# A change to a kernel

A Trainium2 kernel in raw Bass. Each change is traced through the code before it is run; then its result is given, and at the end why.

## The inputs

From the reference program:

~~~python
kernel_name = 'mk_seq_preln_d1_jaxref_r8_62a4be'
~~~

The reference program's inputs, by name, type and shape:

~~~text
L0_attn_hidden_states: float32 [8, 512, 128]
L0_attn_Wq: float32 [128, 1024]
L0_attn_Wk: float32 [128, 1024]
L0_attn_Wv: float32 [128, 1024]
L0_attn_Wo: float32 [1024, 128]
L0_attn_rel_bias: float32 [32, 16]
L0_ffn_keys: float32 [16, 128]
L0_ffn_w1: float32 [16, 512, 128]
L0_ffn_b1: float32 [16, 512]
L0_ffn_w2: float32 [16, 128, 512]
L0_ffn_b2: float32 [16, 128]
L0_ffn_rw: float32 [16, 128]
L0_ffn_rb: float32 [16]
~~~

## The kernel

This version passes the check below. Parts that the changes do not touch are left out, as marked.

~~~python
from contextlib import ExitStack
import concourse.bass as bass
from concourse import mybir
F32 = mybir.dt.float32
F32R = mybir.dt.float32r
BF16 = mybir.dt.bfloat16
U32 = mybir.dt.uint32
I32 = mybir.dt.int32
ALU = mybir.AluOpType
ACT = mybir.ActivationFunctionType
AX = mybir.AxisListType
P = 128
DH = 64
TC = 4
TOP = 4
EPS = 1e-5
BIG = 3.0e38
def layer_kernel(nc, x, wq, wk, wv, wo, rel_bias, onehot, ident, expert_no, before_tok, region, home_row, pad,
                 block_no, upto, seg_row, par_step, experts, b2, keys_t, rw_t, rb, out):
    T, D = x.shape
    S = TC * P
    NB = T // S
    LAST = NB - 1
    NCH = T // P
    H = wq.shape[1] // DH
    NPR = H // 2
# ... lines 27 to 29 left out
    NBUCKET = rel_bias.shape[0]
    ROLL = 2 * S
    STRIP = S + (TC - 1) * P
    NEAR = 3 * P
    FAR = (STRIP - NEAR) // 2
    VW = 2 * P
    TILES = 2 * TC
    CHUNKS = NPR * TILES
    VISITS = NPR * TC
# ... lines 39 to 42 left out
    UN = 8
# ... lines 44 to 49 left out
    assert EARLY <= ((T - S) * TOP - NE * (BLK - 1)) // BLK
    PEEL = 2 * UN
    LAG = 2
# ... lines 53 to 55 left out
    CH_D = TC // 2
# ... lines 57 to 60 left out
    with ExitStack() as ctx:
        def sb(name, shape, dt=F32, stack=ctx):
            return stack.enter_context(nc.sbuf_tensor(name, shape, dt))
        def sem(name):
            return ctx.enter_context(nc.semaphore(name))
        x_all = sb("x_all", [P, NCH, D])
        idn = sb("idn", [P, P])
# ... lines 68 to 71 left out
        rstd = sb("rstd", [P, 2, TC])
# ... lines 73 to 114 left out
        AHEAD = max(0, NE * EW - (H - 1) * STRIP)
        shared = sb("shared", [P, AHEAD + H * STRIP + PROBS])
        strips = shared[:, AHEAD:AHEAD + H * STRIP].rearrange("p (h m) -> p h m", h=H)
        prob = shared[:, AHEAD + H * STRIP:].rearrange("p (c h s) -> p c h s", c=TC, h=2)
# ... lines 119 to 121 left out
        xnt_hi = sb("xnt_hi", [P, S], F32R, attn)
# ... lines 123 to 130 left out
        nmax = sb("nmax", [P, TILES], stack=attn)
        rsum = sb("rsum", [P, TILES], stack=attn)
        rinv = sb("rinv", [P, TILES], stack=attn)
        turned = sb("turned", [P, 2, TC, TC, 2, BK], stack=attn)
        pt_d = sb("pt_d", [P, 2, TC, TC, 2, BK], stack=attn)
        pt_e = sb("pt_e", [P, 2, TC, 2 * P], stack=attn)
# ... lines 137 to 139 left out
        stage.append(pt_e[:].rearrange("p h j q -> p (h j q)")[:, 0:H * DH])
# ... lines 141 to 145 left out
        roll_dram = nc.dram_tensor("roll_dram", [H, ROLL], F32, kind="Internal").ap()
        pt_dram = nc.dram_tensor("pt_dram", [2, 2, P, TC, TC * 2 * BK], F32, kind="Internal").ap()
        xs_dram = nc.dram_tensor("xs_dram", [NE * REGION + BLK, D + 1], F32, kind="Internal").ap()
        y_dram = nc.dram_tensor("y_dram", [TOP * T, D], F32, kind="Internal").ap()
        y_rows = y_dram.rearrange("(n p k c) d -> n p k c d", p=P, k=TOP, c=TC)
        banks = [ctx.enter_context(nc.psum_tensor(f"bank{n}", [P, 512], F32)) for n in range(8)]
        ps_s, ps_t, ps_a, ps_o = banks[0:4], banks[4:6], banks[6], banks[7]
        ld_x0, ld_x1, ld_x, ld_c, ld_w = sem("ld_x0"), sem("ld_x1"), sem("ld_x"), sem("ld_c"), [sem(f"ld_w{n}") for n in "kqv"]
        ld_wo, roll_st, ld_strip = sem("ld_wo"), sem("roll_st"), [sem(f"ld_strip{g}") for g in range(H // TC)]
        ld_r, one_rdy, bf_rdy = sem("ld_r"), sem("one_rdy"), sem("bf_rdy")
        w_hi_rdy, w_lo_rdy = sem("w_hi_rdy"), sem("w_lo_rdy")
        roll_mm, roll_cp = sem("roll_mm"), sem("roll_cp")
        far_mm, far_cp, far_rdy, far_late = sem("far_mm"), sem("far_cp"), sem("far_rdy"), sem("far_late")
        half_rdy = sem("half_rdy")
        st_rdy, mv_rdy, ve_rdy, rstd_rdy, xn_rdy = (sem(n) for n in ("st_rdy", "mv_rdy", "ve_rdy", "rstd_rdy", "xn_rdy"))
        xt_rdy, xhi_rdy, xlo_rdy = sem("xt_rdy"), sem("xhi_rdy"), sem("xlo_rdy")
        k_rdy, q_rdy, v_rdy = sem("k_rdy"), sem("q_rdy"), sem("v_rdy")
# ... lines 163 to 169 stand in the diff
        st2, mv2, ve2, rstd2, xn2 = (sem(n) for n in ("st2", "mv2", "ve2", "rstd2", "xn2"))
        xt2_rdy, xcp_rdy, l_rdy, lg_rdy, top_rdy, idx_rdy = (sem(n) for n in (
            "xt2_rdy", "xcp_rdy", "l_rdy", "lg_rdy", "top_rdy", "idx_rdy"))
        diff_rdy, idxf_rdy, ev_rdy, es_rdy, ei_rdy, wt_rdy = (sem(n) for n in (
            "diff_rdy", "idxf_rdy", "ev_rdy", "es_rdy", "ei_rdy", "wt_rdy"))
        pick_rdy, mask_rdy, rank_rdy, free_rdy, carry_rdy, sel_rdy, slotf_rdy, slot_rdy = (sem(n) for n in (
            "pick_rdy", "mask_rdy", "rank_rdy", "free_rdy", "carry_rdy", "sel_rdy", "slotf_rdy", "slot_rdy"))
        copy_rdy, sent = sem("copy_rdy"), [sem("sent_even"), sem("sent_odd")]
        ld_ex, tab, at_rdy = sem("ld_ex"), sem("tab"), sem("at_rdy")
        def far_strips(a, first, end):
            return strips[:, first:end, a * (FAR + NEAR):a * (FAR + NEAR) + FAR]
        def far_bias(a, first, end):
            return far_sb[:, a, first:end].unsqueeze(2).broadcast_to([P, end - first, FAR])
        def pair_after(b, i, k):
            return divmod(b * NPR + i + k, NPR)
        def before(b, i, k):
            return divmod(b * NPR + i - k, NPR)
        def score_bank(v, hh):
            return ps_s[(2 * v + hh) % 4]
        def route_bank(n):
            return ps_a if n == LAST else ps_t[1]
        def run_steps(step, drain):
            for b in range(NB):
# ... lines 193 to 195 left out
        def exists(b):
            return b >= 0
        def goes_on(b):
            return b <= LAST
# ... lines 200 to 206 left out
        def route_pe(pe, n, stage_no):
            to = route_bank(n)
            if stage_no == 0:
                pe.wait_ge(xn2, (n + 1) * TC)
                for c in range(TC):
                    mm = pe.transpose(to[:, c * P:(c + 1) * P], copies[:, c, 0, 0:D], idn[:])
                mm.then_inc(xt2_rdy, 1)
            elif stage_no == 1:
                pe.wait_ge(xcp_rdy, n + 1)
                for c in range(TC):
                    mm = pe.matmul(to[:, c * NE:(c + 1) * NE], xt[:, c * P:(c + 1) * P], rk[:], start=True, stop=True)
                mm.then_inc(l_rdy, 1)
            else:
# ... lines 220 to 222 left out
                for c in range(TC):
                    mm = pe.matmul(to[:, (c + 1) * NE:(TC + 1) * NE], ones_bf[:],
                                   mask[:, c:c + 1, :].broadcast_to([P, TC - c, NE]),
                                   start=False, stop=True, skip_group_check=True)
                mm.then_inc(rank_rdy, 1)
        SCATTERS = TC * TOP
        SENT = SCATTERS // 2 * 16
        def route_pool(pool, n, stage_no):
            if stage_no == "rstd":
                if n:
                    for parity in range(2):
                        pool.wait_ge(sent[parity], n * SENT)
                    pool.nop(nofuse=True)
                pool.wait_ge(ve2, n + 1)
                pool.tensor_tensor(rstd[:, 1], var_eps[:, 1], minus_half[:], ALU.pow).then_inc(rstd2, 1)
            elif stage_no == "copy":
                pool.wait_ge(xn2, (n + 1) * TC)
                pool.nop(nofuse=True)
                pool.tensor_copy(copies[:, :, 1, 0:D], copies[:, :, 0, 0:D]).then_inc(copy_rdy, 1)
                pool.tensor_copy(copies[:, :, :, D], home_sb[:, bass.ds(n * TC, TC), 0:2]).then_inc(copy_rdy, 1)
            else:
                k, c = stage_no // TC, stage_no % TC
                if stage_no == 0:
                    pool.wait_ge(copy_rdy, n * 4 + 2)
                    pool.wait_ge(slot_rdy, n + 1)
                    pool.nop(nofuse=True)
                if k >= 2 and c == 0:
                    pool.wait_ge(sent[k % 2], n * SENT + SENT // 2)
                    pool.nop(nofuse=True)
                    pool.tensor_copy(copies[:, :, k % 2, D:D + 1], home_sb[:, bass.ds(n * TC, TC), k:k + 1])\
                        .then_inc(copy_rdy, 1)
                    pool.wait_ge(copy_rdy, n * 4 + k + 1)
                    pool.nop(nofuse=True)
                pool.indirect_dma_start(xs_dram, bass.IndirectOffsetOnAxis(
                    ap=slot[:, c * TOP + k:c * TOP + k + 1], axis=0), copies[:, c, k % 2, :], None).then_inc(sent[k % 2], 16)
        def moments_of(dve, n, q, stage_no, st, mv, ve):
# ... lines 259 to 261 left out
            elif stage_no == 1:
# ... lines 263 to 269 left out
        def normalise(dve, n, q, to, ready, done):
            dve.wait_ge(ready, n + 1)
            for c in range(TC):
                dve.tensor_scalar(to[:, c, :], x_all[:, bass.ds(n * TC + c, 1), :], moments[:, q, c, 0:1],
                                  rstd[:, q, c:c + 1], ALU.subtract, ALU.mult).then_inc(done, 1)
        def route_dve(dve, n, stage_no):
# ... lines 276 to 280 left out
            elif stage_no == 3:
                normalise(dve, n, 1, copies[:, :, 0, 0:D], rstd2, xn2)
            elif stage_no == 4:
# ... lines 284 to 286 left out
            elif stage_no == 5:
# ... lines 288 to 291 left out
            elif stage_no == 6:
# ... lines 293 to 298 left out
            elif stage_no == 7:
                dve.wait_ge(idx_rdy, (n + 1) * TC)
                dve.tensor_copy(idxf[:], idx[:, :, 0:TOP]).then_inc(idxf_rdy, 1)
            elif stage_no == 8:
# ... lines 303 to 305 left out
            elif stage_no == 9:
# ... lines 307 to 309 left out
            elif stage_no == 10:
                dve.wait_ge(ev_rdy, n + 1)
                dve.tensor_reduce(esum[:], ev[:], AX.X, ALU.add).then_inc(es_rdy, 1)
            elif stage_no == 11:
                dve.wait_ge(es_rdy, n + 1)
                dve.reciprocal(einv[:], esum[:]).then_inc(ei_rdy, 1)
            elif stage_no == 12:
# ... lines 317 to 319 left out
            elif stage_no == 13:
# ... lines 321 to 323 left out
            elif stage_no == 14:
# ... lines 325 to 329 left out
            elif stage_no == 15:
# ... lines 331 to 337 left out
        def early_table(dve, stage_no):
# ... lines 339 to 347 left out
            elif stage_no == 1:
# ... lines 349 to 353 left out
                dve.tensor_reduce(ends16[:], cum, AX.X, ALU.add).then_inc(tab, 1)
            elif stage_no == 2:
                dve.wait_ge(tab, 6)
                dve.tensor_tensor(past, blkno_sb[:, 0:EARLY].unsqueeze(2).broadcast_to([1, EARLY, NE]),
                                  ends16[:].unsqueeze(1).broadcast_to([1, EARLY, NE]), ALU.is_ge).then_inc(tab, 1)
            elif stage_no == 3:
                dve.wait_ge(tab, 7)
                dve.tensor_reduce(eob[:], past, AX.X, ALU.add).then_inc(tab, 1)
            elif stage_no == 4:
                dve.wait_ge(tab, 8)
                dve.tensor_scalar(par_at[:, 0:EARLY], eob[:], float(NE - 1), float(EW), ALU.min, ALU.mult).then_inc(at_rdy, 1)
                dve.tensor_tensor(past, past, jump16[:].unsqueeze(1).broadcast_to([1, EARLY, NE]), ALU.mult).then_inc(tab, 1)
            else:
                dve.wait_ge(tab, 9)
                dve.tensor_reduce(hops16[:], past, AX.X, ALU.add).then_inc(tab, 1)
                dve.wait_ge(tab, 10)
# ... lines 370 to 389 stand in the diff
        def _(sp):
            sp.dma_start(rb_sb[:], rel_bias).then_inc(ld_c, 16)
            sp.dma_start(onehot_sb, onehot.rearrange("n (a m) -> n a m", a=2)).then_inc(ld_c, 16)
            sp.dma_start(x_all[:, 0:TC, :], x[0:S].rearrange("(n p) d -> p n d", p=P)).then_inc(ld_x0, 16)
            sp.dma_start(idn[:], ident).then_inc(ld_c, 16)
            for n, w in enumerate((wk, wq, wv)):
                sp.dma_start(stage[n], w).then_inc(ld_w[n], 16)
            sp.wait_ge(roll_cp, 2)
            sp.dma_start(roll_dram.rearrange("h (a m) -> h a m", a=2), roll_sb).then_inc(roll_st, 16)
            sp.wait_ge(roll_st, 16)
            def load_strips(g):
                sp.dma_start(strips[:, g * TC:(g + 1) * TC, FAR:FAR + NEAR],
                             bass.AP(roll_dram.tensor, g * TC * ROLL + FAR, [[1, P], [ROLL, TC], [1, NEAR]]))\
                    .then_inc(ld_strip[g], 16)
            def load_expert(e):
                sp.dma_start(params[:, e * EW:e * EW + B2], experts[e]).then_inc(ld_ex, 16)
# ... lines 406 to 434 left out
            def step(b, i):
                turn_weights(b, i)
                n = b * NPR + i + 1
                if 2 <= n < NB:
                    sp.dma_start(x_all[:, n * TC:(n + 1) * TC, :],
                                 x[n * S:(n + 1) * S].rearrange("(n p) d -> p n d", p=P)).then_inc(ld_x, 16)
                if b == LAST:
                    sp.wait_ge(neg_rdy, LAST * CHUNKS + (i + 1) * TILES)
# ... lines 443 to 446 left out
            assert loaded[0] == NE
        @block.gpsimd
        def _(pool):
            pool.memset(minus_half[:], -0.5).then_inc(half_rdy, 1)
            pool.memset(ones[:], 1.0).then_inc(one_rdy, 1)
            pool.memset(ones_bf[:], 1.0).then_inc(one_rdy, 1)
            pool.wait_ge(half_rdy, 1)
            def rsqrt(n):
                pool.wait_ge(ve_rdy, n + 1)
                pool.tensor_tensor(rstd[:, 0], var_eps[:, 0], minus_half[:], ALU.pow).then_inc(rstd_rdy, 1)
            def normalise_probs(b, i, v):
                pool.wait_ge(rinv_rdy, b * VISITS + i * TC + v + 1)
                pool.nop(nofuse=True)
                for hh in range(2):
                    tile = prob[:, v, hh, :]
                    pool.tensor_scalar(tile, tile, rinv[:, 2 * v + hh:2 * v + hh + 1], 1.0, ALU.mult, ALU.mult)\
                        .then_inc(norm_rdy, 1)
# ... lines 464 to 476 stand in the diff
                pool.tensor_copy(far_strips(a, H // 2, H), far_bias(a, H // 2, H)).then_inc(far_late, 1)
            pool.wait_ge(ld_r, LD_R)
            run_steps(step, lambda: None)
        @block.scalar
        def _(act):
            def tokens_hi(n):
                act.wait_ge(xt_rdy, n + 1)
                act.activation(xnt_hi[:], ps_t[1][:], ACT.Copy).then_inc(xhi_rdy, 1)
            def keys_hi(b, i, bank):
                act.wait_ge(k_rdy, b * NPR + i + 1)
                act.activation(k_hi[:, i % 2, :], bank[:], ACT.Copy).then_inc(khi_rdy, 1)
            def queries_hi(b, i, bank):
                act.wait_ge(q_rdy, b * NPR + i + 1)
                act.activation(q_hi[:, i % 2, :], bank[:], ACT.Copy).then_inc(qhi_rdy, 1)
            def values(b, i, bank):
                act.wait_ge(v_rdy, b * NPR + i + 1)
                act.activation(v_sb[:, i // 2 % 2, 2 * (i % 2):2 * (i % 2) + 2, :].rearrange("p c d -> p (c d)"), bank[:],
                               ACT.Copy).then_inc(v_cp, 1)
            def exps(b, i, v, hh):
                n = 2 * v + hh
                act.wait_ge(neg_rdy, b * CHUNKS + TILES * i + n + 1)
                act.activation(prob[:, v, hh, :], prob[:, v, hh, :], ACT.Exp,
                               bias=nmax[:, n:n + 1], scale=-1.0, accum_out=rsum[:, n:n + 1]).then_inc(exp_rdy, 1)
# ... lines 500 to 515 stand in the diff
                    weights_t(*one, 2, 0)
                if (b, i) == (0, 0):
# ... lines 518 to 542 stand in the diff
                act.activation(w_hi[n], stage[n], ACT.Copy).then_inc(w_hi_rdy, 1)
            weights_hi(0)
            weights_hi(1)
            act.wait_ge(far_mm, 1)
            act.activation(far_sb, ps_t[0][:, 0:2 * H].rearrange("p (a h) -> p a h", a=2), ACT.Copy).then_inc(far_cp, 1)
            tokens_hi(0)
            for a in range(2):
                act.wait_ge(roll_mm, a + 1)
                act.activation(roll_sb[:, a, :], ps_s[a][0:H, :], ACT.Copy).then_inc(roll_cp, 1)
            weights_hi(2)
            act.wait_ge(far_cp, 1)
            act.activation(far_strips(0, 0, H // 2), far_bias(0, 0, H // 2), ACT.Copy).then_inc(far_rdy, 1)
            keys_hi(0, 0, ps_s[2])
            queries_hi(0, 0, ps_o)
            run_steps(step, drain)
        @block.vector
        def _(dve):
            def tokens_lo(n):
                dve.wait_ge(xhi_rdy, n + 1)
                dve.tensor_tensor(xnt_lo[:], ps_t[1][:], xnt_hi[:].bitcast(F32), ALU.subtract).then_inc(xlo_rdy, 1)
            def keys_lo(b, i, bank):
                dve.wait_ge(khi_rdy, b * NPR + i + 1)
                dve.tensor_tensor(k_lo[:, i % 2, :], bank[:], k_hi[:, i % 2, :].bitcast(F32), ALU.subtract).then_inc(klo_rdy, 1)
            def queries_lo(b, i, bank):
                dve.wait_ge(qhi_rdy, b * NPR + i + 1)
                dve.tensor_tensor(q_lo[:, i % 2, :], bank[:], q_hi[:, i % 2, :].bitcast(F32), ALU.subtract).then_inc(qlo_rdy, 1)
            def scores(b, i, v, hh):
                n = 2 * v + hh
                if v >= 2 and hh == 0 and (b, i) != (0, 0):
                    dve.wait_ge(t_rdy, (b * NPR + i - 1) * 4 + 2 * (v - 2) + 2)
                dve.wait_ge(s_rdy, b * CHUNKS + TILES * i + n + 1)
                dve.nop(nofuse=True)
                if b == 0 and n == 0:
                    if i % (TC // 2) == 0:
                        dve.wait_ge(ld_strip[2 * i // TC], 16)
                    if i == NPR // 2:
                        dve.wait_ge(far_late, 2)
                    dve.nop(nofuse=True)
                dve.tensor_tensor_reduce(prob[:, v, hh, :], score_bank(v, hh)[:], strips[:, 2 * i + hh, v * P:v * P + S],
                                         -1.0, BIG, ALU.add, ALU.min, nmax[:, n:n + 1]).then_inc(neg_rdy, 1)
# ... lines 583 to 592 stand in the diff
                for hh in range(2):
                    dve.wait_ge(norm_rdy, b * CHUNKS + TILES * i + 2 * v + hh + 1)
                    if hh == 0:
                        dve.nop(nofuse=True)
                    dve.transpose(turned[:, v, :, :, hh, :].rearrange("p k j r -> p j k r"),
                                  prob[:, v, hh, :].rearrange("p (j k c) -> p j k c", k=TC, c=BK)).then_inc(tr_rdy, 1)
            def later_turn(b, i):
                return b * NPR + i > 0
            def residual(b):
                dve.wait_ge(o_rdy, b + 1)
                dve.tensor_tensor(x_all[:, bass.ds(b * TC, TC), :], ps_o[:].rearrange("p (c d) -> p c d", c=TC),
                                  x_all[:, bass.ds(b * TC, TC), :], ALU.add).then_inc(res_rdy, 1)
            def routing_constants(part):
                if part == 0:
                    dve.wait_ge(ld_r, LD_R)
                    dve.tensor_copy(before_bf[:], before_sb).then_inc(bf_rdy, 1)
                    dve.tensor_tensor(keys2[:], keys_sb[:], keys_sb[:], ALU.mult).then_inc(k2_rdy, 1)
                    dve.scalar_tensor_tensor(rk[:], keys_sb[:], 2.0, rw_sb[:], ALU.mult, ALU.add).then_inc(rk_rdy, 1)
# ... lines 611 to 627 stand in the diff
                        dve.wait_ge(ld_x1, 16)
                    if i == NPR - 1:
                        dve.wait_ge(ld_x, 16 * (NB - 2))
                if b < LAST:
# ... lines 632 to 670 stand in the diff
                moments_of(dve, 0, 0, stage_no, st_rdy, mv_rdy, ve_rdy)
            normalise(dve, 0, 0, xn, rstd_rdy, xn_rdy)
            def weights_lo(n):
                dve.wait_ge(w_hi_rdy, n + 1)
                dve.tensor_tensor(w_lo[n], stage[n], w_hi[n].bitcast(F32), ALU.subtract).then_inc(w_lo_rdy, 1)
            weights_lo(0)
            tokens_lo(0)
            weights_lo(1)
            keys_lo(0, 0, ps_s[2])
            queries_lo(0, 0, ps_o)
            dve.wait_ge(far_cp, 1)
            dve.tensor_copy(far_strips(1, 0, H // 2), far_bias(1, 0, H // 2)).then_inc(far_rdy, 1)
            weights_lo(2)
            dve.wait_ge(far_rdy, 2)
            run_steps(step, drain)
        @block.tensor
        def _(pe):
            def tokens_t(n):
                pe.wait_ge(xn_rdy, (n + 1) * TC)
                for c in range(TC):
                    mm = pe.transpose(ps_t[1][:, c * P:(c + 1) * P], xn[:, c, :], idn[:])
                mm.then_inc(xt_rdy, 1)
# ... lines 693 to 702 left out
            def project_v(i, bank):
                cols = slice(i // 2 * VW, (i // 2 + 1) * VW)
                for a in range(2):
                    c = 2 * (i % 2) + a
                    tok = slice(c * P, (c + 1) * P)
                    mm = three(bank[:, a * VW:(a + 1) * VW], xnt_hi[:, tok], xnt_lo[:, tok],
                               w_hi[2][:, cols], w_lo[2][:, cols])
                mm.then_inc(v_rdy, 1)
            def scores(b, i, v):
                done = b * CHUNKS + TILES * i + 2 * v - 2
                if done > 0:
                    pe.wait_ge(neg_rdy, done)
                if v == 0:
                    pe.wait_ge(klo_rdy, b * NPR + i + 1)
                    pe.wait_ge(qlo_rdy, b * NPR + i + 1)
                terms = ((q_lo, k_hi), (q_hi, k_lo), (q_hi, k_hi))
                for m, (q, k) in enumerate(terms):
                    for hh in range(2):
                        rows = slice(DH * hh, DH * hh + DH)
                        mm = pe.matmul(score_bank(v, hh)[:], q[rows, i % 2, v * P:(v + 1) * P], k[rows, i % 2, :],
# ... lines 723 to 747 stand in the diff
                        pe.matmul(ps_a[DH * hh:DH * hh + DH, 2 * P:4 * P], v_sb[:, i // 2 % 2, j, col:col + DH],
                                  pt_e[:, hh, j, :], start=(j == 0), stop=(j == TC - 1))
                for v in range(2):
                    pe.wait_ge(pt_rd[v], 16 * (n + 1))
                for j in range(TC):
                    for hh in range(2):
                        col = (i % 2) * P + DH * hh
                        mm = pe.matmul(ps_a[DH * hh:DH * hh + DH, 0:2 * P], v_sb[:, i // 2 % 2, j, col:col + DH],
                                       pt_d[:, :, :, j, hh, :].rearrange("p v a r -> p (v a) r"),
                                       start=(j == 0), stop=(j == TC - 1))
                mm.then_inc(c_rdy, 1)
            def project_out(b, i):
                pe.wait_ge(c_cp, b * NPR + i + 1)
                if i == 0 and exists(b - 1):
                    pe.wait_ge(res_rdy, b)
                for c in range(TC):
                    mm = pe.matmul(ps_o[:, c * D:(c + 1) * D], ctxt[:, c * P:(c + 1) * P], wo_sb[:, i, :],
                                   start=(i == 0 and c == 0), stop=(i == NPR - 1), skip_group_check=True)
                if i == NPR - 1:
# ... lines 767 to 782 stand in the diff
                    pe.wait_ge(rk_rdy, 1)
                    pe.wait_ge(bf_rdy, 1)
                    pe.wait_ge(lc_rdy, 1)
                if i in ROUTE_PE_MID and exists(b - 1):
                    if ROUTE_PE_MID[i] == 1:
                        pe.wait_ge(lg_rdy, b)
                    else:
                        pe.wait_ge(carry_rdy, b)
                if i == 6 and b < LAST:
                    pe.wait_ge(xlo_rdy, b + 2)
            def step(b, i):
                one, two, up = before(b, i, 1), before(b, i, 2), pair_after(b, i, 1)
                n = b * NPR + i
# ... lines 796 to 835 stand in the diff
            for a in range(2):
                pe.matmul(ps_s[a][0:H, :], rb_sb[:], onehot_sb[:, a, :], start=True, stop=True).then_inc(roll_mm, 1)
            for a, m in ((0, 0), (1, ROLL // 2 - 1)):
                mm = pe.matmul(ps_t[0][:, a * H:(a + 1) * H], onehot_sb[:, a, m:m + 1].broadcast_to([NBUCKET, P]), rb_sb[:],
                               start=True, stop=True)
            mm.then_inc(far_mm, 1)
            tokens_t(0)
            pe.wait_ge(xlo_rdy, 1)
            pe.wait_ge(w_lo_rdy, 1)
            project_k(0, ps_s[2])
            pe.wait_ge(w_lo_rdy, 2)
            project_q(0, ps_o)
            pe.wait_ge(roll_cp, 2)
            pe.wait_ge(far_cp, 1)
            run_steps(step, drain)
        phase.close()
# ... lines 852 to 879 left out
        ld_pad = sem("ld_pad")
        ld_tab, tab2, pad_rdy, pads_sent = (sem(n) for n in ("ld_tab", "tab2", "pad_rdy", "pads_sent"))
        ld_xb = [sem(f"ld_xb{j}") for j in range(UN)]
        xbt_rdy, xbhi_rdy, xblo_rdy, w1hi_rdy, w1lo_rdy = (sem(n) for n in (
            "xbt_rdy", "xbhi_rdy", "xblo_rdy", "w1hi_rdy", "w1lo_rdy"))
        hh_rdy, gelu_rdy = sem("hh_rdy"), sem("gelu_rdy")
        y_mm, home_rdy, yb_rdy = sem("y_mm"), sem("home_rdy"), sem("yb_rdy")
        y_sent = [sem(f"y_sent{j}") for j in range(UN)]
        ld_y = [[sem(f"ld_y{a}_{k}") for k in range(TOP)] for a in range(YB)]
        weighed, sum_d, sum_p = sem("weighed"), sem("sum_d"), sem("sum_p")
        st_out = sem("st_out")
        def starts(m, lag):
            return not isinstance(m, int) or m >= lag
        def run_blocks(eng, step, drain, regs=None, table=None, rest=None):
# ... lines 894 to 905 left out
            for first, end in ((PEEL // UN, EARLY // UN), (EARLY // UN, REST)):
                if first == EARLY // UN and rest:
                    rest()
                with eng.Fori(first, end) as it:
# ... lines 910 to 921 left out
        TAIL_POOL = {m: (2 * m - 4, 2 * m - 3) for m in range(2, 2 + SCATTERS // 2)}
# ... lines 923 to 926 left out
        def _(sp):
# ... lines 928 to 952 left out
            def rest():
                sp.wait_ge(at_rdy, 4)
                sp.wait_ge(ld_pad, 16)
                for parity in range(2):
                    sp.wait_ge(sent[parity], NB * SENT)
                sp.wait_ge(pads_sent, NE * 16)
            sp.wait_ge(at_rdy, 2)
            for parity in range(2):
                sp.wait_ge(sent[parity], LAST * SENT)
# ... lines 962 to 969 left out
            for n in range(NB):
# ... lines 971 to 974 left out
                if n + YB < NB:
                    fetch(n + YB)
            sp.wait_ge(st_out, 16 * NB)
        @block.gpsimd
        def _(pool):
            route_pool(pool, LAST, "rstd")
            route_pool(pool, LAST, "copy")
            def step(m, j):
# ... lines 983 to 988 left out
                if isinstance(m, int):
                    for q in TAIL_POOL.get(m, ()):
                        route_pool(pool, LAST, q)
            run_blocks(pool, step, lambda: None)
            for n in range(NB):
                here = x_all[:, n * TC + CH_D:(n + 1) * TC, :]
                for k in range(TOP):
# ... lines 996 to 998 left out
                    pool.tensor_tensor(here, here, yk[:, n % YB, k, CH_D:TC, :], ALU.add).then_inc(sum_p, 1)
        @block.scalar
        def _(act):
# ... lines 1002 to 1004 left out
            at = [act.alloc_register(f"a_at{j}") for j in range(LAG + UN)]
# ... lines 1006 to 1008 left out
            def weights_hi(m, q):
                w = act.snap(at[LAG + q], min_val=0, max_val=(NE - 1) * EW)
                act.activation(w1_hi[:, q % 2, :], params[:, bass.ds(w, F)], ACT.Copy).then_inc(w1hi_rdy, 1)
            def gelu(m, q):
                w = act.snap(at[LAG + q], min_val=0, max_val=(NE - 1) * EW)
# ... lines 1014 to 1018 left out
            def step(m, j):
                turned_hi(m, j)
                weights_hi(m, j)
                if isinstance(m, int) and m in TAIL_ACT:
                    route_act(act, LAST, TAIL_ACT[m])
# ... lines 1024 to 1027 left out
            run_blocks(act, step, drain, at, par_at, lambda: act.wait_ge(at_rdy, 4))
            for n in range(NB):
# ... lines 1030 to 1035 left out
        def _(dve):
            def table(stage_no):
# ... lines 1038 to 1048 left out
                elif stage_no == 1:
# ... lines 1050 to 1058 left out
                elif stage_no == 2:
                    dve.wait_ge(tab2, 8)
                    dve.tensor_reduce(ends[:], cum[:], AX.X, ALU.add).then_inc(tab2, 1)
                elif stage_no == 3:
# ... lines 1063 to 1065 left out
                elif stage_no == 4:
# ... lines 1067 to 1069 left out
                elif stage_no == 5:
                    dve.wait_ge(tab2, 11)
                    dve.tensor_reduce(stepf[:], steps[:], AX.X, ALU.add).then_inc(tab2, 1)
                elif stage_no == 6:
# ... lines 1074 to 1085 left out
            for stage_no in range(4):
                route_dve(dve, LAST, stage_no)
            at = [dve.alloc_register(f"v_at{j}") for j in range(LAG + UN)]
# ... lines 1089 to 1092 left out
            def weights_lo(m, q):
                w = dve.snap(at[LAG + q], min_val=0, max_val=(NE - 1) * EW)
# ... lines 1095 to 1097 left out
            def finish(m, q):
                j = q % UN
                w = dve.snap(at[LAG + q], min_val=0, max_val=(NE - 1) * EW)
# ... lines 1101 to 1106 left out
            def step(m, j):
# ... lines 1108 to 1111 left out
                if isinstance(m, int):
                    for stage_no in TAIL_DVE.get(m, ()):
                        route_dve(dve, LAST, stage_no)
# ... lines 1115 to 1123 left out
            run_blocks(dve, step, drain, at, par_at, lambda: dve.wait_ge(at_rdy, 4))
            for n in range(NB):
                for k in range(TOP):
                    dve.wait_ge(ld_y[n % YB][k], 16 * (n // YB + 1))
                    for c in range(CH_D):
                        if k:
                            dve.wait_ge(sum_d, n * SUM_D + (k - 1) * CH_D + c + 1)
                        here = x_all[:, n * TC + c, :]
                        dve.scalar_tensor_tensor(here, yk[:, n % YB, k, c, :], wt[:, n * TC + c, k:k + 1], here,
                                                 ALU.mult, ALU.add).then_inc(sum_d, 1)
        @block.tensor
        def _(pe):
            pe.wait_ge(ld_ex, LD_EX)
            pe.wait_ge(at_rdy, 2)
            at = [pe.alloc_register(f"p_at{j}") for j in range(LAG + UN)]
            def turn(m, q):
# ... lines 1140 to 1143 left out
                for c in range(BC):
                    mm = pe.transpose(ps_xt[:, c * P:(c + 1) * P], xb[:, j, c, 0:D], idn[:])
                mm.then_inc(xbt_rdy, 1)
            def hidden(m, q):
# ... lines 1148 to 1152 left out
                for f in range(FC):
# ... lines 1154 to 1156 left out
                    mm = pe.matmul(to, w1_hi[:, q % 2, units], hi, start=False, stop=True)
                    if f % BCH == BCH - 1:
                        mm.then_inc(hh_rdy, 1)
            def second(m, q):
                w = pe.snap(at[LAG + q], min_val=0, max_val=(NE - 1) * EW)
# ... lines 1162 to 1164 left out
                for c in range(BC):
                    for f in range(FC):
                        mm = pe.matmul(ps_y[:, c * D:(c + 1) * D], act_h[:, q % 2, f, c * P:(c + 1) * P],
                                       params[:, bass.ds(w + (W2 + f * D), D)], start=(f == 0), stop=(f == FC - 1))
                mm.then_inc(y_mm, 1)
            def step(m, j):
                turn(m, j)
                if isinstance(m, int) and m in TAIL_PE:
                    if TAIL_PE[m] == 2:
                        pe.wait_ge(lg_rdy, NB)
                    route_pe(pe, LAST, TAIL_PE[m])
# ... lines 1176 to 1183 left out
            run_blocks(pe, step, drain, at, par_at, lambda: pe.wait_ge(at_rdy, 4))
_INS = ["x", "wq", "wk", "wv", "wo", "rel_bias", "onehot", "ident", "expert_no", "before_tok", "region", "home_row", "pad",
         "block_no", "upto", "seg_row", "par_step", "experts", "b2", "keys_t", "rw_t", "rb"]
def kernel(**inputs):
# ... lines 1188 to 1193 left out
    B, S, D = hs.shape
    NBUCKET, H = a["L0_attn_rel_bias"].shape
# ... lines 1196 to 1235 left out
~~~

## The check

Each version is built for the chip and then run in the instruction-level simulator with its race detector on. The run must end, and the outputs must be finite and agree with the reference within bounds. A version can fail by a data race, a semaphore race, a deadlock, NaN or inf, wrong values, a read of memory that it has not written, or a refusal by the build. The simulator fills memory that was never written with NaN and refuses most reads of bytes that still belong to an earlier tile.

## Change 1, to the kernel above

~~~diff
--- before.py
+++ after.py
@@ -163,7 +163,7 @@
         khi_rdy, klo_rdy, qhi_rdy, qlo_rdy, v_cp = (sem(n) for n in ("khi_rdy", "klo_rdy", "qhi_rdy", "qlo_rdy", "v_cp"))
         s_rdy, neg_rdy, exp_rdy, rinv_rdy, norm_rdy = (sem(n) for n in
                                                        ("s_rdy", "neg_rdy", "exp_rdy", "rinv_rdy", "norm_rdy"))
-        t_rdy, pt_act, pt_dve = sem("t_rdy"), sem("pt_act"), sem("pt_dve")
+        t_rdy, pt_cp = sem("t_rdy"), sem("pt_cp")
         tr_rdy, pt_wr, pt_rd = sem("tr_rdy"), [sem(f"pt_wr{v}") for v in range(2)], [sem(f"pt_rd{v}") for v in range(2)]
         c_rdy, c_cp, o_rdy, res_rdy = (sem(n) for n in ("c_rdy", "c_cp", "o_rdy", "res_rdy"))
         k2_rdy, kk_rdy, rk_rdy, lc_rdy = sem("k2_rdy"), sem("kk_rdy"), sem("rk_rdy"), sem("lc_rdy")
@@ -370,20 +370,23 @@
                 dve.scalar_tensor_tensor(row_at[:, 0:EARLY], blkno_sb[:, 0:EARLY], float(BLK), hops16[:], ALU.mult, ALU.add)\
                     .then_inc(at_rdy, 1)
         EARLY_TABLE = {5: (0, 1), 6: (2, 3), 7: (4, 5)}
-        ROUTE_DVE = {2: (0, 1, 2), 3: (3,), 4: (5, 6, 7, 8, 9), 5: (15, 16), 6: (10, 11, 12)}
-        ROUTE_DVE_FIRST = {4: (4,), 5: (13, 14)}
+        ROUTE_DVE = {2: (0, 1, 2), 3: (3,), 4: (7, 8, 9), 5: (15, 16)}
+        ROUTE_DVE_LATE = {3: (4, 5, 6), 4: (13, 14), 5: (10, 11, 12)}
         ROUTE_PE = {3: 0}
         ROUTE_PE_MID = {3: 1, 4: 2}
         ROUTE_ACT = {3: 0, 5: 1}
-        ROUTE_POOL = {(2, 0): ("rstd",), (3, 1): ("copy",)}
-        SCATTER_AT = 5 * TC + 1
+        ROUTE_POOL = {(2, 2): ("rstd",), (3, 2): ("copy",)}
+        SCATTER_AT = [(5, 0), (5, 1)] + [(i, v) for i in (6, 7, 8, 9) for v in range(3)] + [(10, 0), (10, 1)]
+        assert len(SCATTER_AT) == SCATTERS and NPR == 8
         def scatters_at(b, i, v):
-            here = i * TC + v - SCATTER_AT
-            for n, at in ((b - 2, here + VISITS), (b - 1, here)):
-                span = VISITS - SCATTER_AT if n == LAST - 1 else VISITS - SCATTER_AT + TC + 2
-                if exists(n) and 0 <= at < span:
-                    for q in range(at * SCATTERS // span, (at + 1) * SCATTERS // span):
-                        yield n, q
+            if 0 <= b - 2 < LAST - 1 and (i + NPR, v) in SCATTER_AT:
+                yield b - 2, SCATTER_AT.index((i + NPR, v))
+            if 0 <= b - 1 < LAST - 1 and (i, v) in SCATTER_AT:
+                yield b - 1, SCATTER_AT.index((i, v))
+            if b == LAST and i >= 5:
+                here, span = (i - 5) * TC + v, (NPR - 5) * TC
+                for q in range(here * SCATTERS // span, (here + 1) * SCATTERS // span):
+                    yield LAST - 1, q
         phase = ctx.enter_context(ExitStack())
         block = phase.enter_context(nc.Block())
         @block.sync
@@ -464,13 +467,13 @@
             def step(b, i):
                 for v in range(TC):
                     normalise_probs(b, i, v)
-                    if (i, v) == (1, 0) and b < LAST:
+                    if (i, v) == (0, 3) and b < LAST:
                         rsqrt(b + 1)
+                    for n, q in scatters_at(b, i, v):
+                        route_pool(pool, n, q)
                     if exists(b - 1):
                         for stage_no in ROUTE_POOL.get((i, v), ()):
                             route_pool(pool, b - 1, stage_no)
-                    for n, q in scatters_at(b, i, v):
-                        route_pool(pool, n, q)
             rsqrt(0)
             pool.wait_ge(far_cp, 1)
             for a in range(2):
@@ -500,16 +503,16 @@
             def weights_t(b, i, v, hh):
                 act.wait_ge(t_rdy, (b * NPR + i) * 4 + 2 * (v - 2) + hh + 1)
                 act.activation(pt_e[:, hh, :, (v - 2) * P:(v - 1) * P], ps_t[hh][:].rearrange("p (j q) -> p j q", j=TC), ACT.Copy)\
-                    .then_inc(pt_act, 1)
+                    .then_inc(pt_cp, 1)
             def context(b, i):
                 act.wait_ge(c_rdy, b * NPR + i + 1)
                 act.activation(ctxt[:, ::-1], ps_a[:], ACT.Copy).then_inc(c_cp, 1)
             def step(b, i):
                 one, two, up = before(b, i, 1), before(b, i, 2), pair_after(b, i, 1)
+                if exists(two[0]):
+                    context(*two)
                 if i == NPR - 1 and b < LAST:
                     tokens_hi(b + 1)
-                if exists(two[0]):
-                    context(*two)
                 exps(b, i, 0, 0)
                 exps(b, i, 0, 1)
                 if exists(one[0]):
@@ -518,25 +521,27 @@
                     values(0, 0, ps_t[1])
                 if goes_on(up[0]):
                     values(*up, ps_a)
-                exps(b, i, 1, 0)
                 if exists(one[0]):
+                    weights_t(*one, 2, 1)
                     weights_t(*one, 3, 0)
-                exps(b, i, 1, 1)
                 if goes_on(up[0]):
                     queries_hi(*up, ps_a)
-                    keys_hi(*up, ps_t[0])
                 if exists(one[0]):
                     weights_t(*one, 3, 1)
+                if goes_on(up[0]):
+                    keys_hi(*up, ps_t[0])
+                exps(b, i, 1, 0)
                 if i in ROUTE_ACT and exists(b - 1):
                     route_act(act, b - 1, ROUTE_ACT[i])
+                exps(b, i, 1, 1)
                 for v in (2, 3):
                     for hh in range(2):
                         exps(b, i, v, hh)
             def drain():
                 context(LAST, NPR - 2)
-                weights_t(LAST, NPR - 1, 2, 0)
-                weights_t(LAST, NPR - 1, 3, 0)
-                weights_t(LAST, NPR - 1, 3, 1)
+                for v in (2, 3):
+                    for hh in range(2):
+                        weights_t(LAST, NPR - 1, v, hh)
                 context(LAST, NPR - 1)
             def weights_hi(n):
                 act.wait_ge(ld_w[n], 16)
@@ -583,10 +588,6 @@
             def reciprocal(b, i, v):
                 dve.wait_ge(exp_rdy, b * CHUNKS + TILES * i + 2 * v + 2)
                 dve.reciprocal(rinv[:, 2 * v:2 * v + 2], rsum[:, 2 * v:2 * v + 2]).then_inc(rinv_rdy, 1)
-            def weights_t(b, i, v, hh):
-                dve.wait_ge(t_rdy, (b * NPR + i) * 4 + 2 * (v - 2) + hh + 1)
-                dve.tensor_copy(pt_e[:, hh, :, (v - 2) * P:(v - 1) * P], ps_t[hh][:].rearrange("p (j q) -> p j q", j=TC))\
-                    .then_inc(pt_dve, 1)
             def turn_blocks(b, i, v):
                 if later_turn(b, i):
                     dve.wait_ge(pt_wr[v], 64 * (b * NPR + i))
@@ -611,17 +612,7 @@
                 else:
                     dve.wait_ge(kk_rdy, 1)
                     dve.tensor_tensor(lconst[:], lrow[:], ps_t[1][:, 0:NE], ALU.subtract).then_inc(lc_rdy, 1)
-            def first(b, i):
-                if i == NPR - 1 and b < LAST:
-                    tokens_lo(b + 1)
-                if (b, i) == (0, 2):
-                    routing_constants(1)
-                if exists(b - 1):
-                    for stage_no in ROUTE_DVE_FIRST.get(i, ()):
-                        route_dve(dve, b - 1, stage_no)
             def extras(b, i):
-                if i == 1 and exists(b - 1):
-                    residual(b - 1)
                 if b == 0:
                     if i == 0:
                         routing_constants(0)
@@ -632,39 +623,46 @@
                     if i == 0:
                         for stage_no in range(3):
                             moments_of(dve, b + 1, 0, stage_no, st_rdy, mv_rdy, ve_rdy)
-                    if i == 5:
+                    if i == 6:
                         normalise(dve, b + 1, 0, xn, rstd_rdy, xn_rdy)
+                    if i == NPR - 1:
+                        tokens_lo(b + 1)
                 if exists(b - 1):
                     for stage_no in ROUTE_DVE.get(i, ()):
+                        route_dve(dve, b - 1, stage_no)
+            def late_extras(b, i):
+                if (b, i) == (0, 1):
+                    routing_constants(1)
+                if exists(b - 1):
+                    if i == 1:
+                        residual(b - 1)
+                    for stage_no in ROUTE_DVE_LATE.get(i, ()):
                         route_dve(dve, b - 1, stage_no)
                 if b == LAST:
                     for stage_no in EARLY_TABLE.get(i, ()):
                         early_table(dve, stage_no)
             def step(b, i):
-                one, up = before(b, i, 1), pair_after(b, i, 1)
-                first(b, i)
+                up = pair_after(b, i, 1)
                 scores(b, i, 0, 0)
                 scores(b, i, 0, 1)
+                extras(b, i)
+                reciprocal(b, i, 0)
                 scores(b, i, 1, 0)
                 scores(b, i, 1, 1)
-                reciprocal(b, i, 0)
-                if exists(one[0]):
-                    weights_t(*one, 2, 1)
-                extras(b, i)
                 turn_blocks(b, i, 0)
-                reciprocal(b, i, 1)
                 if goes_on(up[0]):
                     queries_lo(*up, ps_a)
                     keys_lo(*up, ps_t[0])
                 scores(b, i, 2, 0)
+                reciprocal(b, i, 1)
                 scores(b, i, 2, 1)
+                scores(b, i, 3, 0)
                 turn_blocks(b, i, 1)
-                scores(b, i, 3, 0)
                 scores(b, i, 3, 1)
                 reciprocal(b, i, 2)
+                late_extras(b, i)
                 reciprocal(b, i, 3)
             def drain():
-                weights_t(LAST, NPR - 1, 2, 1)
                 residual(LAST)
             dve.wait_ge(ld_x0, 16)
             for stage_no in range(3):
@@ -723,25 +721,21 @@
                                        start=(m == 0), stop=(m == 2))
                         if m == 2:
                             mm.then_inc(s_rdy, 1)
-            def weights_t(b, i, v):
+            def weights_t(b, i, v, hh):
                 n = b * NPR + i
-                for hh in range(2):
-                    pe.wait_ge(norm_rdy, b * CHUNKS + TILES * i + 2 * v + hh + 1)
-                    if v == 3 and hh == 0:
-                        pe.wait_ge(pt_act, 3 * n + 1)
-                    elif v == 3:
-                        pe.wait_ge(pt_dve, n + 1)
-                    elif hh == 0:
-                        pe.wait_ge(klo_rdy, min(n + 2, NB * NPR))
-                    else:
-                        aside_taken(b, i)
-                    for j in range(TC):
-                        mm = pe.transpose(ps_t[hh][:, j * P:(j + 1) * P], prob[:, v, hh, j * P:(j + 1) * P], idn[:])
-                    mm.then_inc(t_rdy, 1)
+                pe.wait_ge(norm_rdy, TILES * n + 2 * v + hh + 1)
+                if v == 3:
+                    pe.wait_ge(pt_cp, 4 * n + hh + 1)
+                elif hh == 0:
+                    pe.wait_ge(klo_rdy, min(n + 2, NB * NPR))
+                else:
+                    aside_taken(b, i)
+                for j in range(TC):
+                    mm = pe.transpose(ps_t[hh][:, j * P:(j + 1) * P], prob[:, v, hh, j * P:(j + 1) * P], idn[:])
+                mm.then_inc(t_rdy, 1)
             def weigh(b, i):
                 n = b * NPR + i
-                pe.wait_ge(pt_act, 3 * n + 3)
-                pe.wait_ge(pt_dve, n + 1)
+                pe.wait_ge(pt_cp, 4 * n + 4)
                 for j in range(TC):
                     for hh in range(2):
                         col = (i % 2) * P + DH * hh
@@ -767,16 +761,19 @@
                     mm.then_inc(o_rdy, 1)
             def aside(b, i):
                 if i in ROUTE_PE and exists(b - 1):
-                    pe.wait_ge(pt_act, 3 * (b * NPR + i))
+                    pe.wait_ge(pt_cp, 4 * (b * NPR + i))
                     route_pe(pe, b - 1, ROUTE_PE[i])
             def aside_mid(b, i):
                 if (b, i) == (0, 1):
+                    pe.wait_ge(pt_cp, 4)
                     pe.wait_ge(one_rdy, 2)
                     pe.wait_ge(k2_rdy, 1)
                     pe.matmul(ps_t[1][:, 0:NE], ones[:], keys2[:], start=True, stop=True).then_inc(kk_rdy, 1)
                 if i in ROUTE_PE_MID and exists(b - 1):
+                    pe.wait_ge(pt_cp, 4 * (b * NPR + i))
                     route_pe(pe, b - 1, ROUTE_PE_MID[i])
                 if i == 6 and b < LAST:
+                    pe.wait_ge(pt_cp, 4 * (b * NPR + i))
                     tokens_t(b + 1)
             def aside_taken(b, i):
                 if (b, i) == (0, 1):
@@ -796,40 +793,42 @@
                 scores(b, i, 0)
                 scores(b, i, 1)
                 if exists(one[0]):
-                    weights_t(*one, 2)
+                    weights_t(*one, 2, 0)
                 if n == 0:
                     pe.wait_ge(w_lo_rdy, 3)
                     project_v(0, ps_t[1])
-                if goes_on(up[0]):
-                    if exists(two[0]):
-                        pe.wait_ge(c_cp, n - 1)
-                    project_v(up[1], ps_a)
                 if n == 2:
                     pe.wait_ge(ld_wo, 16)
                 if exists(two[0]):
                     project_out(*two)
+                if goes_on(up[0]):
+                    project_v(up[1], ps_a)
                 if exists(one[0]):
-                    weights_t(*one, 3)
+                    weights_t(*one, 2, 1)
+                    weights_t(*one, 3, 0)
                 if goes_on(up[0]):
                     pe.wait_ge(v_cp, n + 2)
                     project_q(up[1], ps_a)
+                if exists(one[0]):
+                    weights_t(*one, 3, 1)
+                if goes_on(up[0]):
                     if exists(one[0]):
-                        pe.wait_ge(pt_act, 3 * n - 1)
+                        pe.wait_ge(pt_cp, 4 * n - 1)
                     project_k(up[1], ps_t[0])
                 aside(b, i)
                 scores(b, i, 2)
                 scores(b, i, 3)
+                aside_mid(b, i)
                 if exists(one[0]):
                     if goes_on(up[0]):
                         pe.wait_ge(qlo_rdy, n + 2)
-                    else:
-                        pe.wait_ge(c_cp, n - 1)
                     weigh(*one)
-                aside_mid(b, i)
             def drain():
-                weights_t(LAST, NPR - 1, 2)
+                weights_t(LAST, NPR - 1, 2, 0)
                 project_out(LAST, NPR - 2)
-                weights_t(LAST, NPR - 1, 3)
+                weights_t(LAST, NPR - 1, 2, 1)
+                weights_t(LAST, NPR - 1, 3, 0)
+                weights_t(LAST, NPR - 1, 3, 1)
                 weigh(LAST, NPR - 1)
                 project_out(LAST, NPR - 1)
             pe.wait_ge(ld_c, 48)
~~~

### Trace

1. Hunks in order.
- Semaphores: `pt_act`, `pt_dve` become one `pt_cp`.
- Tables: `ROUTE_DVE`, new `ROUTE_DVE_LATE`, `ROUTE_POOL`, `SCATTER_AT` and `scatters_at` are rescheduled.
- Pool `step`: `rsqrt` moves to (0,3); scatters go ahead of the route stages.
- ACT `step`: `context` goes ahead of `tokens_hi`; all four `weights_t` copies into `pt_e` are now on ACT; exps of v=1 move later.
- DVE: `weights_t` and `first` are removed; `extras` and `late_extras` hold `tokens_lo`, `residual` and the route stages; `step` is reordered.
- PE `weights_t` works per `hh` with `pt_cp` counts; `weigh`, `aside` and `aside_mid` wait on `pt_cp`.
- PE `step` and `drain`: `project_out`, `project_v(ps_a)` and the halves of `weights_t` are reordered; two `c_cp` waits go.

2. Does `pt_cp` count what PE assumes? For pair p, ACT copies (2,0), (2,1), (3,0), (3,1), so their counts are 4p+1 to 4p+4. PE produces `t_rdy` in the same order. PE (3,0) waits `4 * n + hh + 1` = 4p+1, the copy of (2,0), which used `ps_t[0]`. PE (3,1) waits 4p+2, the copy of (2,1) from `ps_t[1]`. `weigh` waits 4p+4. In `step`, `4 * n - 1` = 4(n-1)+3 covers (3,0) before `project_k` writes `ps_t[0]`. All increments come from ACT alone. This closes.

3. Is `pt_e` overwritten under `weigh`? At step n ACT runs `context(*two)` first, which waits `c_rdy` n-1, so `weigh` of pair n-2 is done before the copies of pair n-1. In `drain`, `context(LAST, NPR - 2)` stands ahead of the copies. This closes.

4. Do the removed `c_cp` waits leave `ps_a` open? `project_out(*two)` begins with `pe.wait_ge(c_cp, b * NPR + i + 1)` = n-1, and now stands before `project_v(up[1], ps_a)`. At the last step it also precedes `weigh`. `project_q` waits `v_cp` n+2, and `values` has run n+2 times by step n (twice at step 0). `weigh` waits `qlo_rdy` n+2. These accesses are ordered.

5. Scatter tables: `SCATTER_AT` has 2 + 12 + 2 = 16 entries. For i = 8 to 10 the entries fall in the next batch at (0,0) to (2,1), ahead of `rstd` at (2,2), which waits `sent` at n*SENT. For LAST-1, the 12 visits of i = 5 to 7 spread 16 scatters. At (5,0) the pool waits `slot_rdy`, from route stages in `extras` at i = 5, before DVE's `reciprocal(b, i, 0)`. Stage 3 (i = 3) precedes PE `aside` at i = 3. Stages whose bodies are left out cannot be checked further, but no cycle appears in the printed lines.

6. Does the engine order form a cycle within a step? DVE `reciprocal(b, i, 1)` needs ACT's exps of v=1, after `keys_hi`, after PE's `project_k`; PE needs only copies of pair n-1 and norms of pair n-1 for that. PE `scores(b, i, 2)` needs `neg_rdy` 8n+2, set at the start of the DVE step. DVE `scores(2,0)` needs `t_rdy` of (2,1) of the previous pair, issued earlier on PE. `turn_blocks(b, i, 1)` follows `reciprocal(b, i, 1)`. `late_extras` at i = 3 needs `l_rdy` from `aside_mid`, after PE's `scores(b, i, 3)`, whose needs (`neg_rdy` 8n+4) are already met. No cycle.

7. The token hand-over to the next batch, at b=0. At step i = 6 PE's `aside_mid` runs `tokens_t(1)`, writing `ps_t[1]` and setting `xt_rdy` to 2. At step 7 ACT runs `context(*two)` and then `tokens_hi(1)`, writing `xnt_hi`. DVE then runs `tokens_lo(1)` in `extras`, after `scores(0,7,0,0)` and `(0,1)`, writing `xnt_lo` and setting `xlo_rdy` to 2.

At step 7 `up` = (1,0), so `project_v(up[1], ps_a)` reads `xnt_hi[:, tok]` and `xnt_lo[:, tok]`. Question: which PE wait stands before it? The only `xlo_rdy` wait for batch 1 is in `aside_taken`: `if i == 6 and b < LAST: pe.wait_ge(xlo_rdy, b + 2)`. It is called from `weights_t` in the branch with v=2, hh=1, for pair (0,6). In the old `step`, `weights_t(*one, 2)` ran both halves before `project_v`. In the new one the order is `weights_t(*one, 2, 0)`, `project_out(*two)`, `project_v(up[1], ps_a)`, `weights_t(*one, 2, 1)`. The wait now stands after the reader.

8. Could another wait order it? With n = 7, in PE order:
- `scores(0,7,0)`: `neg_rdy` 54, `klo_rdy` 8, `qlo_rdy` 8, all met by step 6.
- `scores(0,7,1)`: `neg_rdy` 56, still step 6 only.
- `weights_t(0,6,2,0)`: `norm_rdy` 8*6+5 = 53, about the probabilities of pair 6; `klo_rdy` 8.
- `project_out(0,5)`: `c_cp` 6, incremented by ACT's `context`, which now precedes `tokens_hi`. It no longer implies even `xhi_rdy`.

None of these follows `tokens_hi(1)` or `tokens_lo(1)`. `project_v` is printed whole and has no wait. The body of `three` is left out; its call passes only operand views and no batch number, and the prelude gives batch 0 its own `pe.wait_ge(xlo_rdy, 1)`. Nothing printed supplies the order. As the Trainium skill's architecture page says, engines run their own streams and synchronise only through semaphores.

So ACT's write of `xnt_hi` and DVE's write of `xnt_lo` are unordered against PE's read of the same SBUF bytes. If PE goes first, it multiplies batch 0's tokens. DVE must finish two scores of step 7 before `tokens_lo`, which makes overlap or a stale read likely; the missing order exists on any schedule.

9. Remaining places. `project_q` and `project_k` at step 7 come after `weights_t(*one, 2, 1)`, so their reads are guarded. The `ps_t[1]` read by `tokens_hi` and `tokens_lo` is guarded from `weights_t(2,1)` by the same wait. `residual` in `late_extras` at i=1 precedes `project_out` of (b,0) at step 2, which waits `res_rdy`. `routing_constants(1)` at (0,1) waits `kk_rdy`, set by `aside_mid` after `pt_cp` 4; pair 1's (2,1) transpose waits `lc_rdy`. These close.

10. Weighing: the counts, banks and scatter order hold, and no deadlock appears ahead of step 7 of batch 0. The one fault is `project_v` for the next batch moved ahead of its `xlo_rdy` wait, a read in SBUF that nothing orders with the ACT and DVE writes. Stale tokens would also give wrong values of V, but only at the end of the run. The race detector is forecast to stop first, with a data race on `xnt_hi` or `xnt_lo`.

Verdict before the run: it fails with a data race (chance of passing: 4 in 100).

### Result

The version failed with a data race.

~~~text
RaceCondition: Single-core race (core 0)
READ(xnt_hi) without proper synchronization with prior op WRITE(xnt_hi) which is Activation instruction #119, but this READ is only synchronized with Activation instructions through #118.
Prior Instruction I-2984 : ACT Activation wait:S[xt_rdy]>=2 out=[dt.float32r@xnt_hi_set:[[512, 128], [1, 512]]] in=[dt.float32@bank5_set:[[512, 128], [1, 512]], 0, 1, 0] func=ActivationFunctionType.Copy  update:S[xhi_rdy]++1
Current Instruction I-9330 :  PE Matmult out=[dt.float32@bank6_set:[[512, 128], [1, 256]]] in=[dt.float32r@wv_lo_set:[[1024, 128], [1, 256]], dt.float32r@xnt_hi_set:[[512, 128], [1, 128]]] start_tensor_calc=False stop_tensor_calc=False tile_size=(128, 128) tile_position=(0, 0) 
~~~

## Trying a fix

Steps 7 and 8 found this fault. Instruction I-2984 is `tokens_hi(1)` (`xt_rdy` >= 2, writing `xnt_hi`). I-9330 is `project_v` into `ps_a` (bank6). A repair must put the `xlo_rdy` wait ahead of `project_v(up[1], ps_a)`; `weights_t` can keep its new order.

~~~diff
--- before.py
+++ after.py
@@ -803,4 +803,6 @@
                     project_out(*two)
                 if goes_on(up[0]):
+                    if i == NPR - 1:
+                        pe.wait_ge(xlo_rdy, b + 2)
                     project_v(up[1], ps_a)
                 if exists(one[0]):
~~~

`tokens_lo` waits `xhi_rdy`, so one `xlo_rdy` wait orders both writes before `project_v`. The count b + 2 matches batch b + 1. No deadlock is expected: `tokens_t` ran at i = 6, `context` needs only the earlier `weigh`, and DVE needs only the v = 0 scores, issued before the wait. The later wait in `aside_taken` becomes redundant. The main risk is a second fault in left-out route stages or DMA lines. Chance of passing: 85 in 100.

The patched version passed the check.

The run confirms that `xlo_rdy` b + 2 ahead of `project_v` ends the race without deadlock; the patched version was not run on a chip. The patch cures the fault and keeps the change's reordering.

"DVE needs only the v = 0 scores" is too narrow: `tokens_lo` also waits `xhi_rdy`, which ACT sets without needing that `project_v`.

## Why change 1 failed

The rule comes from the Trainium skill's architecture page: engines run independently, and only semaphores order them. A wait on one engine therefore protects what that engine issues after it, and what other engines do once they have waited on a later semaphore from it, but nothing that the engine issued before it.

Before the change, `weights_t(*one, 2)` ran both halves ahead of `project_v`, so the wait inside its hh=1 half covered the reader. With the wait behind the reader, a chip could multiply old or half-written tokens (not run).

The trace in hindsight. The forecast was right. Step 7 decided it by finding the only printed batch-1 `xlo_rdy` wait behind its reader; step 8 showed that no earlier PE wait substitutes for it. Recounted, `neg_rdy` 54 and 56, `norm_rdy` 53, `klo_rdy` 8 and `c_cp` 6 all hold. One clause is too narrow: step 6 says that PE needs "only" copies and norms of pair n-1 before `project_k`, but PE also waits there on `c_cp` n-1 and `v_cp` n+2. ACT sets both ahead of its exps of v=1, so the finding of no cycle stands.

Step 8 left the body of `three` open; the message settles that nothing there supplied the order. Of the two buffers named, it reports `xnt_hi`; the `xnt_lo` pair is not named, though the same missing wait exposes it. Steps 5 and 6 rested partly on left-out route stages; the patched version keeps that schedule and passed, which supports their closing in the simulator.

To carry over. When a combined helper is split and its halves are moved around another operation, list the waits buried in each half and check that every access they protected still comes after them, or after another wait that gives the same order, especially at the batch-crossing step.
